# A change to a kernel

A Trainium2 kernel in raw Bass. Each change is traced through the code before it is run; then its result is given, and at the end why.

## The inputs

From the reference program:

~~~python
kernel_name = 'mk_prb_d4_jaxref_r8_c8f0d7'
~~~

The reference program's inputs, by name, type and shape:

~~~text
L0_attn_hidden_states: float32 [4, 1024, 256]
L0_attn_w_qkv: float32 [768, 256]
L0_attn_b_qkv: float32 [768]
L0_ffn_Wsh_up: float32 [2, 256, 128]
L0_ffn_Wsh_down: float32 [2, 128, 256]
L0_ffn_Wrt_up: float32 [16, 256, 128]
L0_ffn_Wrt_down: float32 [16, 128, 256]
L0_ffn_W_router: float32 [256, 16]
L1_attn_wq: float32 [256, 256]
L1_attn_wk: float32 [256, 256]
L1_attn_wv: float32 [256, 256]
L1_attn_wo: float32 [256, 256]
L1_attn_lq1: float32 [32]
L1_attn_lk1: float32 [32]
L1_attn_lq2: float32 [32]
L1_attn_lk2: float32 [32]
L1_ffn_gate_cp: float32 [2033]
L1_ffn_up_cp: float32 [2033]
L1_ffn_down_cp: float32 [2033]
L2_attn_norm1_w: float32 [256]
L2_attn_norm1_b: float32 [256]
L2_attn_norm2_w: float32 [256]
L2_attn_norm2_b: float32 [256]
L2_attn_time_decay: float32 [256]
L2_attn_time_faaaa: float32 [256]
L2_attn_Wr: float32 [256, 256]
L2_attn_Wk: float32 [256, 256]
L2_attn_Wv: float32 [256, 256]
L2_attn_Wo: float32 [256, 256]
L2_attn_time_mix_r: float32 [1, 1, 256]
L2_attn_time_mix_k: float32 [1, 1, 256]
L2_attn_time_mix_v: float32 [1, 1, 256]
L2_attn_Wcr: float32 [256, 256]
L2_attn_Wck: float32 [256, 768]
L2_attn_Wcv: float32 [768, 256]
L2_attn_cm_mix: float32 [1, 1, 256]
L2_ffn_w_gate_up: float32 [2048, 256]
L2_ffn_w_proj: float32 [256, 1024]
L3_attn_w_qkv: float32 [768, 256]
L3_attn_b_qkv: float32 [768]
L3_attn_w_out: float32 [256, 256]
L3_attn_b_out: float32 [256]
L3_ffn_gate_w: float32 [8, 256]
L3_ffn_w_up: float32 [704, 256]
L3_ffn_w_gate: float32 [704, 256]
L3_ffn_w_down: float32 [256, 704]
L3_ffn_up_A: float32 [8, 16, 256]
L3_ffn_up_B: float32 [8, 704, 16]
L3_ffn_gate_A: float32 [8, 16, 256]
L3_ffn_gate_B: float32 [8, 704, 16]
L3_ffn_down_A: float32 [8, 16, 704]
L3_ffn_down_B: float32 [8, 256, 16]
~~~

## The kernel

This version passes the check below. Parts that the changes do not touch are left out, as marked.

~~~python
import concourse.bass as bass
from concourse import mybir
from contextlib import ExitStack, contextmanager
import numpy as np
F32 = mybir.dt.float32
F16 = mybir.dt.float16
BF16 = mybir.dt.bfloat16
F32R = mybir.dt.float32r
U32 = mybir.dt.uint32
ALU = mybir.AluOpType
ACT = mybir.ActivationFunctionType
AX = mybir.AxisListType
RMAX = bass.bass_isa.ReduceOp.max
RADD = bass.bass_isa.ReduceOp.add
B, S, D = 4, 1024, 256
P = 128
H = P // 2
NT = S // P
KD = D // P
CH = 512
NC = S // CH
TC = CH // P
HD = 16
NM = 16
# ... lines 25 to 29 left out
F1 = 1024
F2 = 768
H3, E3, R3 = 704, 8, 16
M3 = -(-H3 // P)
# ... lines 34 to 40 stand in the diff
M_ROW = 48
class Memory:
    pass
@contextmanager
def stage(nc, *names, pool=False):
    with ExitStack() as ctx:
        sems = [ctx.enter_context(nc.semaphore(n)) for n in names]
        with nc.Block(no_gpsimd_drain=not pool) as block:
            yield (block, *sems)
        for s in sems:
            nc.sync.sem_clear(s)
        nc.all_engine_barrier(sem_only=True)
class Steps:
    def __init__(self, engine, sem):
        self.engine, self.sem, self.count = engine, sem, 0
# ... lines 56 to 59 left out
def view(ap, *dims):
    if len(dims) == 1:
# ... lines 62 to 73 stand in the diff
    def take(self, *dims, dtype=F32):
        n = int(np.prod(dims))
        words = n if dtype in (F32, F32R, U32) else -(-n // 2)
        ap = self.tensor[:, self.at:self.at + words]
        self.at += words
        assert self.at <= self.tensor.shape[1], self.at
        return view(ap if dtype == ap.dtype else ap.bitcast(dtype), *dims)
def rows(dram, p=P):
    return dram.rearrange("(k p) n -> p k n", p=p)
def setup_constants(nc, m, io):
    with stage(nc, "cleared", "selected", "psum_cleared", "tables_in", pool=True) as (block, cleared, selected, psum_cleared, tables_in):
# ... lines 85 to 118 left out
        def _(dve):
            dve.memset(m.ps[:, :, :], 0.0).then_inc(psum_cleared, 1)
            dve.wait_ge(selected, 1)
            dve.tensor_copy(m.ident_h[:, :], m.ident[:, :])
# ... lines 123 to 141 stand in the diff
        @block.scalar
        def _(act):
            for dst, src in pairs[1::2]:
                act.dma_start(dst, src).then_inc(weights_in, 16)
            for dst, src in later[1::2]:
# ... lines 147 to 154 stand in the diff
        (self.src_in, self.stats, self.std_in, self.std_done, self.rstd_in, self.normed, self.turned,
         self.stored) = sems
# ... lines 157 to 160 left out
    def vector(self, dve):
        src = self.src
# ... lines 163 to 169 stand in the diff
            dve.wait_ge(self.stats, t + 1)
# ... lines 171 to 176 left out
        for t in range(NT):
# ... lines 178 to 185 stand in the diff
            for k in range(KD):
                at = (2 * k + t % 2) * P
                last = pe.transpose(self.m.ps[:, self.bank + t // 2, at:at + P], self.dst[:, t, k * P:(k + 1) * P],
                                    self.m.ident[:, :])
# ... lines 190 to 199 stand in the diff
            act.wait_ge(self.turned, 2 * (i + 1))
            cols = slice(2 * i * P, 2 * (i + 1) * P)
            pair = m.ps[:, self.bank + i, :].rearrange("p (k n) -> p k n", k=KD)
            if self.scale_w is None:
                act.activation(self.dst_t[:, :, cols], pair, ACT.Identity).then_inc(self.stored, 1)
            else:
# ... lines 206 to 208 left out
                last.then_inc(self.stored, 1)
def normalise(nc, m, src, dst, dst_t, **options):
    with stage(nc, *Normalisation.SEMAPHORES) as (block, *sems):
        norm = Normalisation(m, src, dst, dst_t, sems, **options)
        @block.vector
        def _(dve):
            norm.vector(dve)
        @block.tensor
        def _(pe):
            norm.tensor(pe)
# ... lines 219 to 229 stand in the diff
        def _(dve):
            first.vector(dve)
            second.vector(dve)
        @block.tensor
        def _(pe):
            first.tensor(pe)
            second.tensor(pe)
        @block.scalar
        def _(act):
            first.scalar(act)
            second.scalar(act)
# ... lines 241 to 247 stand in the diff
    def sums(t):
# ... lines 249 to 255 left out
    else:
        cos, sin = ([v.rearrange("p (h c) -> p h c", c=HD)] * NT for v in table)
    names = ["proj", "taken", "steps", "pool_done", "rotated", "hi", "stacked", "turned", "stored", "cleared",
# ... lines 259 to 265 stand in the diff
        def _(pe):
            def turn(t):
                pe.wait_ge(stacked, 2 * (t + 1))
                if t >= 2:
                    pe.wait_ge(stored, t - 1)
# ... lines 271 to 277 left out
            for t in range(NT):
                if t >= 2:
                    pe.wait_ge(taken, 2 * (t - 1))
                pe.wait_ge(norm.stored, t // 2 + 1)
                if t == 2:
                    pe.wait_ge(norm.stored, NT // 2)
# ... lines 284 to 341 left out
            def store(t):
                act.wait_ge(turned, t + 1)
                b0 = 4 + 2 * (t % 2)
                act.activation(a.qk_t[:, :, :, t * P:(t + 1) * P].rearrange("p n j c -> p j n c"),
                               m.ps[:, b0:b0 + 2, :].bitcast(F16).rearrange("p j (n c) -> p j n c", c=P),
                               ACT.Copy).then_inc(stored, 1)
# ... lines 348 to 390 left out
class MaximumPass:
    SEMAPHORES = ("score_pair_in", "score_pair_out", "max_steps", "max_split", "max_rows_set_0", "max_rows_set_1")
    def __init__(self, m, a, sems):
        self.m, self.a, self.maps = m, a, 4
# ... lines 395 to 426 left out
        before = [i for i in range(n) if self.banks[i] == self.banks[n]]
# ... lines 428 to 435 left out
        _, g, j, qt, c = self.items[n]
# ... lines 437 to 462 left out
    def vector_item(self, dve, n):
        a, out = self.a, self.pair_banks(n)
        dve.wait_ge(self.pair_in, n + 1)
        if self.items[n][0] == "turn":
            g = self.items[n][1]
            if g >= 2:
                dve.wait_ge(self.rows_set[g % 2], 16 * self.maps * (g // 2))
# ... lines 470 to 472 left out
        _, g, j, qt, c = self.items[n]
# ... lines 474 to 481 left out
    def sync_rows(self, sp):
        for n, item in enumerate(self.items):
            if item[0] == "turn":
                g = item[1]
                sp.wait_ge(self.pair_out, n + 1)
                for h in range(self.maps):
                    r0 = M_ROW + 64 * (h % 2)
                    sp.dma_start(self.a.q[r0:r0 + 2, (g * self.maps + h) // 2, :],
# ... lines 490 to 496 stand in the diff
    units = [(c, g, kt) for c in range(NC) for g in range(groups) for kt in range(TC * (c + 1))]
    n_units = len(units)
    last_of = [max(n for n, u in enumerate(units) if u[:2] == (c, g)) for c in range(NC) for g in range(groups)]
# ... lines 500 to 510 left out
    def project_bank(t):
        return 3 if t < TC else 2 + t % 2
    def on_diagonal(n):
        return units[n][2] // TC == units[n][0]
    def first_query(n):
        c, g, kt = units[n]
        return max(kt * P, c * CH) - c * CH
    diagonals = [sum(on_diagonal(i) for i in range(n)) for n in range(n_units + 1)]
# ... lines 519 to 533 stand in the diff
                n, j = divmod(v, pairs)
# ... lines 535 to 544 left out
            def values(n):
# ... lines 546 to 548 left out
                pe.wait_ge(exped, pairs * (n + 1))
                if on_diagonal(n):
                    pe.wait_ge(masked, pairs * diagonals[n + 1])
                if kt == 0 and unit >= 2:
                    pe.wait_ge(evac, unit - 1)
# ... lines 554 to 608 left out
            pe.wait_ge(exped, n_units * pairs)
# ... lines 610 to 613 left out
        def _(act):
            for v in range(pairs * n_units):
                n = v // pairs
                q0 = first_query(n)
                act.wait_ge(scored, v + 1)
                if v >= ring:
                    act.wait_ge(summed, (v - ring) // pairs + 1)
                b = 4 + 2 * (v % 2)
                act.activation(a.p[:, v % ring, :, q0:CH], m.ps[:, b:b + 2, q0:CH], ACT.Exp,
                               scale=HD ** -0.5).then_inc(exped, 1)
        @block.vector
        def _(dve):
            step = Steps(dve, steps)
# ... lines 627 to 634 stand in the diff
                    dve.wait_ge(projected, t - 1)
                dve.tensor_copy(a.yt[:, t % 2, :], m.ps[:, project_bank(t), 0:D]).then_inc(y_stored, 1)
            def give(t, half):
# ... lines 638 to 643 left out
                heads = CH // width
# ... lines 645 to 647 left out
                if maps == 4:
                    y3 = y.rearrange("p (h c) -> p h c", c=HD)
                    step(dve.reciprocal(r, sums[:, :, HD]))
                    dve.tensor_tensor(y3, sums[:, :, 0:HD], r.unsqueeze(2).broadcast_to([P, NM, HD]),
# ... lines 652 to 658 stand in the diff
                    r2 = r.rearrange("p (h s) -> p h s", s=2)
                    y3 = y.rearrange("p (h c) -> p h c", c=vd)
# ... lines 661 to 667 left out
            def finish(piece, t, half):
                if piece == "turn":
                    give(t, half)
                if piece == "back":
# ... lines 672 to 678 stand in the diff
                dve.tensor_copy(a.o[:, unit % places, :], m.ps[:, unit % 2, :]).then_inc(evac, 1)
            for block in range(n_blocks + lag):
                for v in range(2 * block, 2 * block + 2) if block < n_blocks else ():
                    n = v // pairs
                    q0 = first_query(n)
                    if on_diagonal(n):
                        dve.wait_ge(exped, v + 1)
                        diag = a.p[:, v % ring, :, q0:q0 + P]
# ... lines 687 to 693 stand in the diff
                for half in range(halves if piece == "turn" else 1):
                    finish(piece, TC + j, half)
def attention_memory(m, ar, heads, vd, groups, ring):
# ... lines 697 to 713 left out
    pre = Arena(ar.tensor, base)
    a.qk = pre.take(3, 512)
    a.t1 = pre.take(2, 512)
    a.t2 = pre.take(2, 512)
    a.qs = pre.take(2, NM * 64, dtype=F16)
# ... lines 719 to 725 stand in the diff
def gated_memory(data, parts):
    f = Memory()
    ar = Arena(data)
    f.inter = ar.take(3, CH)
    f.gate = ar.take(2, CH)
    ar = Arena(parts)
# ... lines 732 to 738 stand in the diff
               "downed", "added", "steps", "sumsq", "ms_in", "rms_done", pool=rms) as \
            (block, x_high, x_low, upped, silued, gated, high, low, square_even, square_odd, summed,
             downed, added, steps, sumsq, ms_in, rms_done):
        ms, root, inv = (m.small[:, i * NT:(i + 1) * NT] for i in range(3))
        def sums(c):
            return m.ps[:, 0 if c == NC - 1 else 7, 0:TC]
# ... lines 745 to 750 stand in the diff
                c, i = divmod(n, ni)
# ... lines 752 to 823 left out
        def _(dve):
# ... lines 825 to 836 left out
            def mean_squares(c):
                cols = slice(c * TC, (c + 1) * TC)
                dve.wait_ge(sumsq, c + 1)
                dve.tensor_scalar(ms[:, cols], sums(c), 1.0 / F1, RMS_EPS, ALU.mult, ALU.add).then_inc(ms_in, 1)
                dve.wait_ge(rms_done, c + 1)
                step(dve.reciprocal(inv[:, cols], root[:, cols]))
            def add(c):
                for j in range(TC):
                    t = c * TC + j
# ... lines 846 to 855 stand in the diff
                dve.wait_ge(upped, 2 * n + 2)
# ... lines 857 to 899 left out
class Routing:
    SEMAPHORES = ("logits", "route_steps", "shifted", "exped")
    PARTS = 4
    def __init__(self, m, f, w_router, sems):
        self.m, self.f, self.w_router = m, f, w_router
        self.logits, self.steps, self.shifted, self.exped = sems
# ... lines 906 to 915 left out
    def vector(self, dve, part):
# ... lines 917 to 941 left out
        if part == 3:
# ... lines 943 to 945 left out
                                      ALU.is_equal, ALU.mult).then_inc(self.steps, 1)
# ... lines 947 to 953 stand in the diff
    with stage(nc, "upped", "gelued", "downed", "added", *MaximumPass.SEMAPHORES, *Routing.SEMAPHORES) as \
            (block, upped, gelued, downed, added, *sems):
        mp = MaximumPass(m, a, sems[:n_max])
        routing = Routing(m, f, w_router, sems[n_max:])
# ... lines 958 to 963 left out
        def _(pe):
            def down(n, j):
# ... lines 966 to 969 left out
                if j % 2 == 0 and n >= 1:
                    pe.wait_ge(added, u - TC + 2)
# ... lines 972 to 976 left out
            pe.wait_ge(*weights)
# ... lines 978 to 995 left out
        def _(act):
            for n in range(units):
                act.wait_ge(upped, n + 1)
                if n >= 3:
                    act.wait_ge(downed, TC // 2 * (n - 2))
                act.activation(f.mid[:, n % 3, :], m.ps[:, n % 2, :], ACT.Gelu).then_inc(gelued, 1)
                if n == 0:
                    routing.scalar(act)
        @block.vector
        def _(dve):
            def add(n, j):
# ... lines 1007 to 1010 left out
                if e >= 1:
                    dve.wait_ge(added, u - TC + 1)
                out = product(n, j)
                if e < E_SH:
                    dve.tensor_tensor(m.acc[:, t, :], out, m.acc[:, t, :], ALU.add).then_inc(added, 1)
                else:
                    dve.scalar_tensor_tensor(m.acc[:, t, :], out, f.gate_w[:, t, e - E_SH:e - E_SH + 1],
                                             m.acc[:, t, :], ALU.mult, ALU.add).then_inc(added, 1)
            mp.vector_start(dve)
            routing.vector(dve, 0)
            for n in range(units + 1):
# ... lines 1022 to 1024 left out
                for j in range(TC):
                    if j == TC // 2:
                        mp.vector_share(dve, (n, 1))
                    if n >= 1:
# ... lines 1029 to 1034 stand in the diff
    with stage(nc, "windows_in", "basis_in_0", "basis_in_1", "formed", "steps", "turned", "stored", "split",
               pool=True) as \
# ... lines 1037 to 1040 left out
        tiles = [("gu", t) for t in range(nt)] + [("d", t) for t in range(nt)]
        units = []
        for n, (kind, t) in enumerate(tiles):
# ... lines 1044 to 1050 left out
        def _(sp):
            for i, win in enumerate((io.win_gate, io.win_up)):
                sp.dma_start(f.win[:, i, :, :], rows(win)).then_inc(windows_in, 16)
            for h in range(KD):
                sp.dma_start(f.win[:, 2, 4 * h:4 * h + 4, :],
                             io.win_down.rearrange("(h p c) s -> h p c s", p=P, c=4)[h]).then_inc(windows_in, 16)
            for n, (kind, t) in enumerate(tiles):
                if n >= 2:
                    last_use = max(i for i, u in enumerate(units) if u[0] == n - 2)
                    sp.wait_ge(formed, last_use + 1)
# ... lines 1061 to 1078 left out
        def _(pe):
            for i in range(len(units)):
                pe.wait_ge(formed, i + 1)
                if i >= 2:
                    pe.wait_ge(stored, 2 * (i - 1))
                for k in range(KD):
                    last = pe.transpose(m.ps[:, i % 2, k * P:(k + 1) * P], f.w[:, i % 2, k * P:(k + 1) * P],
                                        m.ident[:, :])
                last.then_inc(turned, 1)
        @block.scalar
        def _(act):
            for i, (n, win, out) in enumerate(units):
                act.wait_ge(turned, i + 1)
                turned_w = m.ps[:, i % 2, 0:D].rearrange("p (k n) -> p k n", k=KD)
                if i >= 2:
                    act.wait_ge(split, i - 1)
                act.activation(out[0], turned_w, ACT.Copy).then_inc(stored, 1)
                act.activation(f.whole[:, i % 2, :, :], turned_w, ACT.Copy).then_inc(stored, 1)
        @block.gpsimd
        def _(pool):
            for i, (n, win, out) in enumerate(units):
                pool.wait_ge(stored, 2 * (i + 1))
                pool.tensor_tensor(out[1], f.whole[:, i % 2, :, :], out[0].bitcast(F32), ALU.subtract).then_inc(split, 1)
# ... lines 1102 to 1105 left out
        def _(sp):
            for i, src in enumerate((io.lq1, io.lk1, io.lq2, io.lk2)):
                sp.dma_start(f.lqk[:, i, :], src.partition_broadcast(P)).then_inc(lam_in, 16)
        @block.vector
        def _(dve):
            step = Steps(dve, steps)
            dve.wait_ge(lam_in, 64)
            pair = f.lqk[:, :, :].rearrange("p (a b) n -> p a b n", b=2)
            step(dve.tensor_tensor(f.dot[:, :, :], pair[:, :, 0, :], pair[:, :, 1, :], ALU.mult))
            dve.tensor_reduce(m.small[:, 0:2], f.dot[:, :, :], AX.X, ALU.add).then_inc(dots, 1)
            dve.wait_ge(exped, 1)
            step(dve.tensor_tensor(m.lam[:, :], m.small[:, 2:3], m.small[:, 3:4], ALU.subtract))
            dve.tensor_scalar(m.lam[:, :], m.lam[:, :], LAMBDA_INIT, None, ALU.add)
        @block.scalar
        def _(act):
            act.wait_ge(dots, 1)
            act.activation(m.small[:, 2:4], m.small[:, 0:2], ACT.Exp).then_inc(exped, 1)
def ternary_weights(nc, m, f, wgu, wp):
# ... lines 1124 to 1126 left out
    with stage(nc, "steps", "ready", "turned", "stored") as (block, steps, ready, turned, stored):
# ... lines 1128 to 1151 left out
        def _(pe):
            pe.wait_ge(ready, 1)
            for u in range(len(turns) // 4):
                if u >= 4:
                    pe.wait_ge(stored, u - 3)
                for i in range(4):
                    last = pe.transpose(m.ps[:, u % 4, :].bitcast(BF16)[:, i * P:(i + 1) * P], turns[4 * u + i],
                                        m.ident_b[:, :])
                last.then_inc(turned, 1)
        @block.scalar
        def _(act):
            for u in range(len(turns) // 4):
                act.wait_ge(turned, u + 1)
                act.activation(outs[u], m.ps[:, u % 4, :].bitcast(BF16)[:, 0:4 * P].rearrange("p (i n) -> p i n", n=P),
                               ACT.Copy).then_inc(stored, 1)
def time_mix_scalars(nc, m, w, weights):
    with stage(nc, "steps") as (block, steps):
        @block.vector
        def _(dve):
            dve.wait_ge(*weights)
            dve.tensor_scalar(w.omix[:, :, :], w.mix[:, :, :], -1.0, 1.0, ALU.mult, ALU.add)
        @block.scalar
        def _(act):
            act.wait_ge(*weights)
            act.activation(w.decay[:, :], w.td[:, :], ACT.Exp).then_inc(steps, 1)
            act.wait_ge(steps, 1)
            act.activation(w.decay[:, :], w.decay[:, :], ACT.Exp, scale=-1.0)
            act.activation(w.bonus[:, :], w.tf[:, :], ACT.Exp)
def mixed_with_last(dve, step, out, h_t, mix, omix, j):
    for k in range(KD):
        step(dve.tensor_scalar(out[:, k, :], h_t[:, k, 0:S], omix[:, j, k:k + 1], None, ALU.mult))
        ins = dve.scalar_tensor_tensor(out[:, k, :], h_t[:, k, 1:S + 1], mix[:, j, k:k + 1], out[:, k, :],
                                       ALU.mult, ALU.add)
# ... lines 1185 to 1194 stand in the diff
                pe.wait_ge(mixed, n + 1)
# ... lines 1196 to 1215 left out
        def _(act):
            for u in range(4):
                act.wait_ge(proj, u + 1)
                act.activation(f.kk[:, u // 2, (u % 2) * CH:(u % 2 + 1) * CH], m.ps[:, u, :], ACT.Copy).then_inc(k_kept, 1)
            for u in range(4):
                act.wait_ge(proj, 8 + u + 1)
                act.activation(f.rs[:, u // 2, (u % 2) * CH:(u % 2 + 1) * CH], m.ps[:, u, :],
                               ACT.Sigmoid).then_inc(r_kept, 1)
# ... lines 1224 to 1281 left out
        def _(act):
            for n in range(NC * nf):
                act.wait_ge(upped, n + 1)
                act.activation(f.kc[:, n // nf, n % nf, :], m.ps[:, n % 4, :], ACT.Square).then_inc(squared, 1)
            for t in range(NT):
                act.wait_ge(gate_in, t + 1)
                if t >= 2:
                    act.wait_ge(scaled, t - 1)
                act.activation(f.sg[:, t % 2, :], m.ps[:, 4 + t % 2, 0:D], ACT.Sigmoid).then_inc(gated, 1)
# ... lines 1291 to 1302 left out
def route_pairs(nc, m, f, w_gate):
    with stage(nc, "logits", "kept", "steps", "maxes", "maxes_all", "shifted", "exped", "sums", "sums_all",
# ... lines 1305 to 1326 left out
        def _(act):
            act.wait_ge(shifted, 1)
            act.activation(tw, tw, ACT.Exp).then_inc(exped, 1)
            for n in range(8):
                r, kind, c = n // 4, n // 2 % 2, n % 2
                act.wait_ge(turned, n + 1)
                dst = (f.oh, f.wb)[kind]
                act.activation(dst[:, r, c * CH:(c + 1) * CH], m.ps[:, n, :], ACT.Copy)
        @block.gpsimd
        def _(pool):
            pool.wait_ge(maxes, 1)
            pool.partition_all_reduce(f.red_all[:, 0:2], f.red[:, 0:2], P, RMAX).then_inc(maxes_all, 1)
            pool.wait_ge(sums, 1)
            pool.partition_all_reduce(f.red_all[:, 2:4], f.red[:, 2:4], P, RADD).then_inc(sums_all, 1)
        @block.vector
        def _(dve):
# ... lines 1343 to 1360 left out
            dve.tensor_reduce(f.red[:, 2:4], by_slot, AX.X, ALU.add).then_inc(sums, 1)
# ... lines 1362 to 1364 left out
            for r in range(2):
                for t in range(NT):
                    dve.tensor_scalar(f.ohx[:, r, t, :], m.iota_x[:, :], f.idxf[:, t, r:r + 1], 2.0,
# ... lines 1368 to 1374 stand in the diff
             lowered, masked, u_made, downed, added, *max_sems):
        units = NQ * M3
        tiles = QT // P
# ... lines 1378 to 1411 left out
                        mp.tensor_share(pe, ("first", n))
# ... lines 1413 to 1466 left out
        def _(act):
            def silu(n, r):
                act.wait_ge((firsts, seconds)[r], n + 1)
                if n >= 1:
                    act.wait_ge(gated, 2 * (n - 1) + r + 1)
                act.activation(f.s[:, r, :], part(n, 0), ACT.Silu).then_inc(silued, 1)
            for n in range(units):
                silu(n, 0)
                silu(n, 1)
        @block.vector
        def _(dve):
# ... lines 1478 to 1505 left out
            def add(q):
                mp.vector_share(dve, ("down", q))
# ... lines 1508 to 1514 stand in the diff
            low(1)
# ... lines 1516 to 1529 left out
        def _(pool):
            for n in range(units):
# ... lines 1532 to 1539 left out
                pool.tensor_tensor(f.mixed[:, n % MIXED, :], f.h[:, 0, n % 3, :], f.h[:, 1, n % 3, :],
# ... lines 1541 to 1546 stand in the diff
        def sb(name, shape, dt=F32):
# ... lines 1548 to 1554 stand in the diff
        m.mask_row = sb("mask_row", [P, 2, P], BF16)
        m.mask_col = sb("mask_col", [P, 2, P], BF16)
# ... lines 1557 to 1562 left out
        m.small = sb("small", [P, 8 * NM])
        m.norm = sb("norm", [P, 2, 11 * NT])
# ... lines 1565 to 1571 stand in the diff
            with nc.sbuf_tensor(name, [P, words], dt) as tensor:
                yield tensor
        def start(arena):
            ar = Arena(arena)
            m.acc = ar.take(NT, D)
            m.xn_t = ar.take(KD, S)
            return ar
        with place("arena0", ARENA) as arena:
            ar = start(arena)
            wqkv = ar.take(KD, 3 * D)
            bqkv = ar.take(3 * D)
            wup = ar.take(E_SH + E_RT, KD, F0)
            wdown = ar.take(E_SH + E_RT, D)
            wroute = ar.take(KD, E_RT)
# ... lines 1586 to 1594 stand in the diff
            f = Memory()
            ar = Arena(arena, a.free)
# ... lines 1597 to 1599 left out
            f.idx = ar.take(NT, 8, dtype=U32)
# ... lines 1601 to 1609 stand in the diff
            ar = start(arena)
            wqkv = ar.take(KD, 3 * D)
            wo = ar.take(KD, D)
            turn = (ar.take(2 * NM * HD), ar.take(2 * NM * HD))
            ar = Arena(parts)
# ... lines 1615 to 1623 stand in the diff
                f.win = ar.take(3, F1 // P, NSEG)
# ... lines 1625 to 1629 left out
                spline_weights(nc, m, f, io, wg, wu, wd)
                lambda_scalar(nc, m, f, io)
# ... lines 1632 to 1641 stand in the diff
            ar = start(arena)
# ... lines 1643 to 1658 left out
            with place("making2", rest) as making:
# ... lines 1660 to 1667 left out
                f.thr = ar.take(ng)
# ... lines 1669 to 1675 stand in the diff
            with nc.Fori(0, B) as b:
                with place("mixes2", rest) as data:
# ... lines 1678 to 1684 left out
                    f.kk = ar.take(KD, S)
                    f.st = ar.take(KD, S)
# ... lines 1687 to 1694 stand in the diff
                    f = gated_memory(data, parts)
# ... lines 1696 to 1705 stand in the diff
            bo = ar.take(D)
# ... lines 1707 to 1715 left out
            early = [(wqkv, rows(io.w_qkv3)), (bqkv, io.b_qkv3.partition_broadcast(P)), (wo, rows(io.w_out3)),
                     (bo, io.b_out3.partition_broadcast(P)), (w.route, rows(io.route3))]
            late = [(w.up, rows(io.up3)), (w.gate, rows(io.gate3)), (w.down, rows(io.down3)),
# ... lines 1719 to 1729 stand in the diff
            f.top = ar.take(NT, 8)
# ... lines 1731 to 1745 left out
            f.mixed = ar.take(MIXED, QT)
# ... lines 1747 to 1760 stand in the diff
    cos, sin = np.cos(ang).astype(np.float32), np.sin(ang).astype(np.float32)
    return (np.ascontiguousarray(np.concatenate([cos, cos], 1)),
            np.ascontiguousarray(np.concatenate([-sign * sin, sign * sin], 1)))
def spline_grid(n_ctrl):
# ... lines 1765 to 1769 left out
    parts = [0.5 * (-f + 2 * f ** 2 - f ** 3), 0.5 * (2 - 5 * f ** 2 + 3 * f ** 3),
             0.5 * (f + 4 * f ** 2 - 3 * f ** 3), 0.5 * (-f ** 2 + f ** 3)]
# ... lines 1772 to 1776 left out
    return window, basis.astype(np.float32)
# ... lines 1778 to 1784 stand in the diff
    o["b_qkv0"] = t(v["L0_attn_b_qkv"][order])
# ... lines 1786 to 1789 left out
    o["cos1"], o["sin1"] = (np.tile(np.repeat(x, 2, axis=0).ravel(), 2) for x in rotation_tables(-1.0, NM // 2))
# ... lines 1791 to 1827 left out
def kernel(**inputs):
# ... lines 1829 to 1832 left out
    io = Memory()
    io.__dict__.update({n: nc.dram_tensor(n, a.shape, mybir.dt.from_np(a.dtype), kind="ExternalInput").ap()
# ... lines 1835 to 1839 left out
~~~

## The check

Each version is built for the chip and then run in the instruction-level simulator with its race detector on. The run must end, and the outputs must be finite and agree with the reference within bounds. A version can fail by a data race, a semaphore race, a deadlock, NaN or inf, wrong values, a read of memory that it has not written, or a refusal by the build. The simulator fills memory that was never written with NaN and refuses most reads of bytes that still belong to an earlier tile.

## Change 1, to the kernel above

~~~diff
--- before.py
+++ after.py
@@ -34,7 +34,7 @@
 LAMBDA_INIT = 0.2
 NSEG = 6
 GROUP = 64
-ARENA = 43440
+ARENA = 49584
 QT = 256
 NQ = S // QT
 MIXED = M3 + 4
@@ -62,12 +62,16 @@
         return ap
     names = " ".join(f"d{i}" for i in range(len(dims)))
     return ap.rearrange(f"p ({names}) -> p {names}", **{f"d{i}": n for i, n in enumerate(dims)})
-def sum_so_far(m, batch, t):
-    return sum_place(m, batch if m.acc is None else None, t)
-def sum_place(m, batch, t):
-    if batch is None:
-        return m.acc[:, t, :]
-    return m.x[:, bass.ds(batch * NT + t, 1), :].rearrange("p a c -> p (a c)")
+def tiles_of(dram):
+    return dram.rearrange("b (t p) n -> p (b t) n", p=P)
+def fetch_next(sp, m, src, batch):
+    sp.sem_clear(m.x_in)
+    sp.sem_clear(m.stored)
+    sp.dma_start(m.x[:, :, :], tiles_of(src)[:, bass.ds(batch * NT + NT, NT), :]).then_inc(m.x_in, 16)
+def store_sums(sp, m, dst, batch, added):
+    for t in range(0, NT, TC):
+        sp.wait_ge(added, t + TC)
+        sp.dma_start(tiles_of(dst)[:, bass.ds(batch * NT + t, TC), :], m.acc[:, t:t + TC, :]).then_inc(m.stored, 16)
 class Arena:
     def __init__(self, tensor, start=0):
         self.tensor, self.at = tensor, start
@@ -123,19 +127,25 @@
             dve.tensor_copy(m.ident_b[:, :], m.ident[:, :])
         @block.sync
         def _(sp):
-            sp.dma_start(m.x[:, 0:NT, :], rows(io.x[0])).then_inc(tables_in, 16)
-            n = 1
+            sp.dma_start(m.x[:, :, :], rows(io.x[0])).then_inc(m.x_in, 16)
+            for c in range(NC):
+                sp.dma_start(m.sums[B, c * CH:(c + 1) * CH, :], io.x[B, c * CH:(c + 1) * CH, :]).then_inc(m.stored, 16)
+            n = 0
             for i, (cos, sin) in enumerate(((io.cos0, io.sin0), (io.cos3, io.sin3))):
                 sp.dma_start(m.cos[:, i, :, :], rows(cos)).then_inc(tables_in, 16)
                 sp.dma_start(m.sin[:, i, :, :], rows(sin)).then_inc(tables_in, 16)
                 n += 2
             sp.wait_ge(tables_in, 16 * n)
-def load_weights(nc, pairs, later=(), later_in=None):
+def load_weights(nc, m, pairs, later=(), later_in=None, fetch=None):
     with stage(nc, "weights_in") as (block, weights_in):
         @block.sync
         def _(sp):
             for dst, src in pairs[0::2]:
                 sp.dma_start(dst, src).then_inc(weights_in, 16)
+            if fetch is not None:
+                sp.wait_ge(m.x_in, 16)
+                sp.sem_clear(m.x_in)
+                sp.dma_start(m.x[:, :, :], rows(fetch[0])).then_inc(m.x_in, 16)
             for dst, src in later[0::2]:
                 sp.dma_start(dst, src).then_inc(later_in, 16)
             sp.wait_ge(weights_in, 16 * len(pairs))
@@ -147,8 +157,8 @@
                 act.dma_start(dst, src).then_inc(later_in, 16)
 class Normalisation:
     SEMAPHORES = ("src_in", "stats", "std_in", "std_done", "rstd_in", "normed", "tile_turned", "pair_stored")
-    def __init__(self, m, src, dst, dst_t, sems, xload=None, bias=None, scale_w=None, scale_b=None, after=None):
-        self.m, self.src, self.dst, self.dst_t, self.xload, self.bias = m, src, dst, dst_t, xload, bias
+    def __init__(self, m, src, dst, dst_t, sems, fetched=False, bias=None, scale_w=None, scale_b=None, after=None):
+        self.m, self.src, self.dst, self.dst_t, self.fetched, self.bias = m, src, dst, dst_t, fetched, bias
         self.scale_w, self.scale_b = scale_w, scale_b
         self.after = after
         self.bank = 4 if after is None else 0
@@ -163,7 +173,7 @@
         for t in range(NT):
             if self.after is not None:
                 dve.wait_ge(self.after.normed, t + 1)
-            if self.xload is not None and t % 2 == 0:
+            if self.fetched and t % 2 == 0:
                 dve.wait_ge(self.src_in, t // 2 + 1)
             dve.bn_stats(self.st[:, t, :], src[:, t, :]).then_inc(self.stats, 1)
         for t in range(NT):
@@ -178,8 +188,8 @@
             dve.tensor_scalar(self.dst[:, t, :], src[:, t, :], self.var[:, t, 0:1], self.rstd[:, t:t + 1],
                               ALU.subtract, ALU.mult).then_inc(self.normed, 1)
         if self.bias is not None:
-            dve.tensor_tensor(self.m.x[:, bass.ds(self.xload * NT, NT), :], src[:, :, :],
-                              self.bias[:, :].unsqueeze(1).broadcast_to([P, NT, D]), ALU.add)
+            dve.wait_ge(self.normed, NT)
+            dve.tensor_tensor(src[:, :, :], src[:, :, :], self.bias[:, :].unsqueeze(1).broadcast_to([P, NT, D]), ALU.add)
     def tensor(self, pe):
         for t in range(NT):
             pe.wait_ge(self.normed, t + 1)
@@ -190,10 +200,12 @@
             last.then_inc(self.turned, 1)
     def scalar(self, act):
         m = self.m
-        if self.xload is not None:
+        if self.fetched:
+            act.wait_ge(m.x_in, 16)
             for t in range(0, NT, 2):
-                act.activation(self.src[:, t:t + 2, :], m.x[:, bass.ds(self.xload * NT + t, 2), :],
-                               ACT.Copy).then_inc(self.src_in, 1)
+                if t % TC == 0:
+                    act.wait_ge(m.stored, 16 * (t // TC + 1))
+                act.activation(self.src[:, t:t + 2, :], m.x[:, t:t + 2, :], ACT.Copy).then_inc(self.src_in, 1)
         act.wait_ge(self.std_in, NT + 1)
         act.activation(self.std, self.veps, ACT.Sqrt).then_inc(self.std_done, 1)
         for i in range(NT // 2):
@@ -219,11 +231,11 @@
         @block.scalar
         def _(act):
             norm.scalar(act)
-def normalise_twice(nc, m, f, batch, scale_w, scale_b):
+def normalise_twice(nc, m, f, scale_w, scale_b):
     n = len(Normalisation.SEMAPHORES)
     seconds = [f"second_{name}" for name in Normalisation.SEMAPHORES]
     with stage(nc, *Normalisation.SEMAPHORES, *seconds, pool=True) as (block, *sems):
-        first = Normalisation(m, m.acc, f.xn, m.xn_t, sems[:n], xload=batch)
+        first = Normalisation(m, m.acc, f.xn, m.xn_t, sems[:n], fetched=True)
         second = Normalisation(m, f.xn, f.n, f.h_t[:, :, 1:S + 1], sems[n:], scale_w=scale_w, scale_b=scale_b,
                                after=first)
         @block.vector
@@ -241,7 +253,7 @@
         @block.gpsimd
         def _(pool):
             pool.memset(f.h_t[:, :, 0:1], 0.0)
-def attention_operands(nc, m, a, src, batch, out_bias, wqkv, bias, table, rms, heads, vd):
+def attention_operands(nc, m, a, out_bias, wqkv, bias, table, rms, heads, vd):
     gh = 2 * NM
     behind = 1 if rms else 0
     lag = 2 + behind
@@ -259,7 +271,7 @@
              "rms_in", "rms_std", "squared"]
     with stage(nc, *names, *Normalisation.SEMAPHORES, pool=True) as (block, proj, taken, steps, pool_done, rotated, hi, stacked, turned, stored,
                                cleared, rms_in, rms_std, squared, *norm_sems):
-        norm = Normalisation(m, src, a.xn, m.xn_t, norm_sems, xload=batch, bias=out_bias)
+        norm = Normalisation(m, m.acc, a.xn, m.xn_t, norm_sems, fetched=True, bias=out_bias)
         def slots(stack, buf):
             return stack[:, buf, :].rearrange("p (h s c) -> p h s c", h=NM, c=HD)
         @block.tensor
@@ -490,7 +502,7 @@
                                  self.a.mrow[2 * h:2 * h + 2, g % 2, :]).then_inc(self.rows_set[g % 2], 16)
         for rows_set in self.rows_set:
             sp.wait_ge(rows_set, 16 * NM // 2)
-def attention(nc, m, a, maps, width, wout, out_scale, batch=None, stored=None):
+def attention(nc, m, a, maps, width, wout, out_scale, batch, fetch=None, store=None):
     groups, pairs = NM // maps, maps // 2
     ring = a.p.shape[1]
     lag = 2
@@ -519,15 +531,12 @@
     with stage(nc, "scored", "exped", "masked", "summed", "evac", "turned", "steps", "given", "y_turned", "y_stored",
                "projected", "added") as \
             (block, scored, exped, masked, summed, evac, turned, steps, given, y_turned, y_stored, projected, added):
-        if stored is not None:
-            out, out_stored = stored
-            by_batch = out.rearrange("b (t p) n -> p (b t) n", p=P)
-            @block.sync
-            def _(sp):
-                for t in range(0, NT, TC):
-                    sp.wait_ge(added, t + TC)
-                    tiles = bass.ds(batch * NT + t, TC)
-                    sp.dma_start(by_batch[:, tiles, :], m.x[:, tiles, :]).then_inc(out_stored, 16)
+        @block.sync
+        def _(sp):
+            if fetch is not None:
+                fetch_next(sp, m, fetch, batch)
+            if store is not None:
+                store_sums(sp, m, store, batch, added)
         @block.tensor
         def _(pe):
             def score(v):
@@ -627,8 +636,8 @@
             keep = m.tri[:, :].unsqueeze(1).broadcast_to([P, 2, P])
             def add(t):
                 dve.wait_ge(projected, t + 1)
-                dve.scalar_tensor_tensor(sum_place(m, batch, t), m.ps[:, project_bank(t), D:2 * D], out_scale,
-                                         sum_so_far(m, batch, t), ALU.mult, ALU.add).then_inc(added, 1)
+                dve.scalar_tensor_tensor(m.acc[:, t, :], m.ps[:, project_bank(t), D:2 * D], out_scale, m.acc[:, t, :],
+                                         ALU.mult, ALU.add).then_inc(added, 1)
             def keep_back(t):
                 dve.wait_ge(y_turned, t + 1)
                 if t >= 2:
@@ -652,7 +661,7 @@
                                       ALU.mult).then_inc(given, 1)
                     if wout is None:
                         dve.wait_ge(given, u + 1)
-                        dve.tensor_tensor(sum_place(m, batch, t), m.acc[:, t, :], y, ALU.add).then_inc(added, 1)
+                        dve.tensor_tensor(m.acc[:, t, :], m.acc[:, t, :], y, ALU.add).then_inc(added, 1)
                 else:
                     vd = 2 * HD
                     pair = sums.rearrange("p (h s) c -> p h s c", s=2)
@@ -672,7 +681,7 @@
                     keep_back(t)
                 if piece == "project":
                     add(t)
-            def store(unit):
+            def keep_sums(unit):
                 dve.wait_ge(summed, last_of[unit] + 1)
                 if unit >= places:
                     dve.wait_ge(turned, halves * TC)
@@ -687,7 +696,7 @@
                         dve.tensor_tensor(diag, diag, keep, ALU.min).then_inc(masked, 1)
                 for n in range(per_block * (block - lag), per_block * (block - lag + 1)):
                     if n in last_of:
-                        store(last_of.index(n))
+                        keep_sums(last_of.index(n))
                 if block in finishing:
                     finish(*finishing[block])
             for piece, j in in_a_row:
@@ -719,7 +728,6 @@
     a.ks = pre.take(2, NM * 64, dtype=F16)
     pre = Arena(ar.tensor, key_place)
     a.xn = pre.take(NT, D)
-    a.x_in = pre.take(NT, D)
     return a
 GATED_WORDS = 5 * CH
 FFN_PARTS = 2 * KD * S + 4 * F1 // P * CH
@@ -732,7 +740,7 @@
     f.x = ar.take(2, KD, S, dtype=F32R)
     f.h = ar.take(2, 2, F1 // P, CH, dtype=F32R)
     return f
-def gated_ffn(nc, m, f, wg, wu, wd, rms, batch):
+def gated_ffn(nc, m, f, wg, wu, wd, rms, batch, store):
     ni = F1 // P
     units = NC * ni
     with stage(nc, "x_high", "x_low", "upped", "silued", "gated", "high", "low", "square_even", "square_odd", "summed",
@@ -745,6 +753,9 @@
         def adds(n):
             return (ni - 1) * (n // ni) + n % ni
         products = [(0, 0), (0, 1), (1, 0)][:1 + len(wg)]
+        @block.sync
+        def _(sp):
+            store_sums(sp, m, store, batch, added)
         @block.tensor
         def _(pe):
             def up(n):
@@ -846,10 +857,10 @@
                     dve.wait_ge(downed, t // 2 + 1)
                     out = m.ps[:, 6 + j // 2, (j % 2) * D:(j % 2 + 1) * D]
                     if rms:
-                        dve.scalar_tensor_tensor(sum_place(m, batch, t), out, inv[:, t:t + 1], m.acc[:, t, :],
+                        dve.scalar_tensor_tensor(m.acc[:, t, :], out, inv[:, t:t + 1], m.acc[:, t, :],
                                                  ALU.mult, ALU.add).then_inc(added, 1)
                     else:
-                        dve.tensor_tensor(sum_place(m, batch, t), out, m.acc[:, t, :], ALU.add).then_inc(added, 1)
+                        dve.tensor_tensor(m.acc[:, t, :], out, m.acc[:, t, :], ALU.add).then_inc(added, 1)
             split_x(0)
             for n in range(units):
                 dve.wait_ge(silued, n + 1)
@@ -947,7 +958,7 @@
             step.count += 2 * NT
             dve.wait_ge(self.steps, step.count)
             step(dve.tensor_tensor(f.gate_w[:, :, :], f.gate_w[:, :, :], f.prob[:, :, :], ALU.add))
-def experts(nc, m, f, a, w_router, wup, wdown, weights):
+def experts(nc, m, f, a, w_router, wup, wdown, weights, batch, fetch):
     ne = E_SH + E_RT
     units = NC * ne
     n_max = len(MaximumPass.SEMAPHORES)
@@ -1029,6 +1040,7 @@
                         add(n - 1, j)
         @block.sync
         def _(sp):
+            fetch_next(sp, m, fetch, batch)
             mp.sync_rows(sp)
 def spline_weights(nc, m, f, io, wg, wu, wd):
     nt = F1 // P
@@ -1185,10 +1197,13 @@
         if k == 0:
             step(ins)
     return ins
-def time_mix(nc, m, f, w):
+def time_mix(nc, m, f, w, batch, fetch):
     order = (("k", w.wk, 1), ("v", w.wv, 2), ("r", w.wr, 0))
     with stage(nc, "mixed", "steps", "proj", "k_kept", "kv_made", "r_kept", "wkv", "outed", "added", "summed") as \
             (block, mixed, steps, proj, k_kept, kv_made, r_kept, wkv, outed, added, summed):
+        @block.sync
+        def _(sp):
+            fetch_next(sp, m, fetch, batch)
         @block.tensor
         def _(pe):
             for n, (name, wt, j) in enumerate(order):
@@ -1368,7 +1383,7 @@
                                       ALU.is_equal, ALU.mult).then_inc(spread, 1)
                 for t in range(NT):
                     dve.tensor_copy(f.wx[:, r, t, :], f.tw[:, t, r:r + 1].broadcast_to([P, P])).then_inc(spread, 1)
-def lora_experts(nc, m, f, w, a, batch, weights):
+def lora_experts(nc, m, f, w, a, batch, fetch, weights):
     with stage(nc, "low_in", "low_read", "low_made", "firsts", "seconds", "silued", "gated", "weighted", "mixed",
                "lowered", "masked", "u_made", "downed", "added", *MaximumPass.SEMAPHORES, pool=True) as \
             (block, low_in, low_read, low_made, firsts, seconds, silued, gated, weighted, mixed,
@@ -1508,7 +1523,7 @@
                 dve.wait_ge(downed, q + 1)
                 for j in range(tiles):
                     t = q * tiles + j
-                    dve.tensor_tensor(sum_place(m, batch, t), sum_place(m, batch, t), m.ps[:, 3, j * D:(j + 1) * D],
+                    dve.tensor_tensor(m.acc[:, t, :], m.acc[:, t, :], m.ps[:, 3, j * D:(j + 1) * D],
                                       ALU.add).then_inc(added, 1)
             mp.vector_start(dve)
             low(0)
@@ -1541,6 +1556,7 @@
                                    ALU.add).then_inc(mixed, 1)
         @block.sync
         def _(sp):
+            fetch_next(sp, m, fetch, batch)
             mp.sync_rows(sp)
 def program(nc, io, out):
     with ExitStack() as ctx:
@@ -1548,7 +1564,10 @@
             return ctx.enter_context(nc.sbuf_tensor(name, shape, dt))
         m = Memory()
         m.ps = ctx.enter_context(nc.psum_tensor("ps", [P, 8, CH], F32))
-        m.x = sb("x_all", [P, B * NT, D])
+        m.x = sb("x_next", [P, NT, D])
+        m.sums = nc.dram_tensor("sums", (B + 1, S, D), F32, kind="Internal").ap()
+        m.x_in = ctx.enter_context(nc.semaphore("next_in"))
+        m.stored = ctx.enter_context(nc.semaphore("sums_stored"))
         m.ident = sb("ident", [P, P])
         m.ident_h = sb("ident_h", [P, P], F16)
         m.ident_b = sb("ident_b", [P, P], BF16)
@@ -1565,7 +1584,6 @@
         m.lam = sb("lam", [P, 1])
         setup_constants(nc, m, io)
         late_in = ctx.enter_context(nc.semaphore("late_in"))
-        out_stored = ctx.enter_context(nc.semaphore("out_stored"))
         late_done = 0
         @contextmanager
         def place(name, words, dt=F32):
@@ -1586,9 +1604,8 @@
             early = [(wqkv, rows(io.w_qkv0)), (bqkv, io.b_qkv0.partition_broadcast(P)), (wroute, rows(io.w_router0))]
             late = [*[(wup[:, :, k, :], io.w_up0[:, k * P:(k + 1) * P, :].rearrange("e p n -> p e n"))
                       for k in range(KD)],
-                    (wdown, io.w_down0.rearrange("e p n -> p e n")),
-                    *[(m.x[:, i * NT:(i + 1) * NT, :], rows(io.x[i])) for i in range(1, B)]]
-            load_weights(nc, early, late, late_in)
+                    (wdown, io.w_down0.rearrange("e p n -> p e n"))]
+            load_weights(nc, m, early, late, late_in)
             late_done += 16 * len(late)
             base = ar.at
             a = attention_memory(m, ar, NM, HD, NM // 4, 8)
@@ -1601,9 +1618,9 @@
             f.idxf = ar.take(NT, 8)
             f.mid = ar.take(3, CH)
             with nc.Fori(0, B) as b:
-                attention_operands(nc, m, a, m.acc, b, None, wqkv, bqkv, 0, False, NM, HD)
-                experts(nc, m, f, a, wroute, wup, wdown, (late_in, late_done))
-                attention(nc, m, a, 4, 32, None, 1.0, b)
+                attention_operands(nc, m, a, None, wqkv, bqkv, 0, False, NM, HD)
+                experts(nc, m, f, a, wroute, wup, wdown, (late_in, late_done), b, io.x)
+                attention(nc, m, a, 4, 32, None, 1.0, b, store=m.sums)
         fixed, split = 2 * NT * D + 3 * KD * D + KD * D + 4 * NM * HD, 6 * KD * F1
         rest = ARENA - fixed - split
         with place("arena1", fixed) as arena, place("weight_parts1", split, F32R) as parts:
@@ -1615,9 +1632,9 @@
             wg = [ar.take(KD, F1, dtype=F32R) for _ in range(2)]
             wu = [ar.take(KD, F1, dtype=F32R) for _ in range(2)]
             wd = [ar.take(F1 // P, D, dtype=F32R) for _ in range(2)]
-            load_weights(nc, [(wqkv[:, :, j * D:(j + 1) * D], rows(w)) for j, w in
+            load_weights(nc, m, [(wqkv[:, :, j * D:(j + 1) * D], rows(w)) for j, w in
                               enumerate((io.wq1, io.wk1, io.wv1))] + [(wo, rows(io.wo1)),
-                              (turn[0], io.cos1.partition_broadcast(P)), (turn[1], io.sin1.partition_broadcast(P))])
+                              (turn[0], io.cos1.partition_broadcast(P)), (turn[1], io.sin1.partition_broadcast(P))], fetch=m.sums)
             with place("making1", rest) as making:
                 f = Memory()
                 ar = Arena(making)
@@ -1632,10 +1649,10 @@
             with nc.Fori(0, B) as b:
                 with place("attention1", rest) as data:
                     a = attention_memory(m, Arena(data), NM // 2, 2 * HD, NM // 2, 6)
-                    attention_operands(nc, m, a, m.acc, b, None, wqkv, None, turn, True, NM // 2, 2 * HD)
-                    attention(nc, m, a, 2, 64, wo, 1.0 - LAMBDA_INIT)
+                    attention_operands(nc, m, a, None, wqkv, None, turn, True, NM // 2, 2 * HD)
+                    attention(nc, m, a, 2, 64, wo, 1.0 - LAMBDA_INIT, b, fetch=m.sums)
                 with place("ffn1", rest - FFN_PARTS) as data, place("ffn_parts1", FFN_PARTS, F32R) as parts:
-                    gated_ffn(nc, m, gated_memory(data, parts), wg, wu, wd, False, b)
+                    gated_ffn(nc, m, gated_memory(data, parts), wg, wu, wd, False, b, m.sums)
         fixed, split = 12000, 3 * KD * F1
         rest = ARENA - fixed - split
         with place("arena2", fixed) as arena, place("weights2", split, F32R) as parts:
@@ -1669,7 +1686,7 @@
                 f.sc = ar.take(ng, dtype=BF16)
                 early = [(f.raw[:, 0:n_gu].rearrange("p (t n) -> p t n", n=D), rows(io.w_gate_up)),
                          (f.raw[:, n_gu:n_gu + n_p].rearrange("p (t n) -> p t n", n=F1), rows(io.w_proj))]
-                load_weights(nc, early, late, late_in)
+                load_weights(nc, m, early, late, late_in, fetch=m.sums)
                 late_done += 16 * len(late)
                 ternary_weights(nc, m, f, wgu, wp)
             time_mix_scalars(nc, m, w, (late_in, late_done))
@@ -1687,8 +1704,8 @@
                     f.kc = Arena(data, 2 * NT * D + KD * (S + 1) + KD * S).take(NC, F2 // P, CH)
                     f.sg = Arena(data).take(2, D)
                     f.tmp = Arena(data, 2 * D).take(D)
-                    normalise_twice(nc, m, f, b, w.n1w, w.n1b)
-                    time_mix(nc, m, f, w)
+                    normalise_twice(nc, m, f, w.n1w, w.n1b)
+                    time_mix(nc, m, f, w, b, m.sums)
                     normalise(nc, m, f.xn, f.n, f.h_t[:, :, 1:S + 1], scale_w=w.n2w, scale_b=w.n2b)
                     channel_mix(nc, m, f, w)
                 with place("ffn2", rest - FFN_PARTS) as data, place("ffn_parts2", FFN_PARTS, F32R) as parts:
@@ -1696,10 +1713,9 @@
                     ar = Arena(data, GATED_WORDS)
                     f.acc = ar.take(NC, CH)
                     f.sq = ar.take(2, CH)
-                    gated_ffn(nc, m, f, [wgu[:, :, 0:F1]], [wgu[:, :, F1:2 * F1]], [wp], True, b)
+                    gated_ffn(nc, m, f, [wgu[:, :, 0:F1]], [wgu[:, :, F1:2 * F1]], [wp], True, b, m.sums)
         with place("arena3", ARENA) as arena:
-            ar = Arena(arena)
-            m.xn_t = ar.take(KD, S)
+            ar = start(arena)
             wqkv = ar.take(KD, 3 * D)
             bqkv = ar.take(3 * D)
             wo = ar.take(KD, D)
@@ -1719,11 +1735,10 @@
                     (w.a[:, :, 0:P], rows(io.up_a)), (w.a[:, :, P:2 * P], rows(io.gate_a)),
                     (w.b[:, 0, :], io.up_b), (w.b[:, 1, :], io.gate_b), (w.da, rows(io.down_a)),
                     (w.db, io.down_b)]
-            load_weights(nc, early, late, late_in)
+            load_weights(nc, m, early, late, late_in, fetch=m.sums)
             late_done += 16 * len(late)
             base = ar.at
             a = attention_memory(m, ar, NM, HD, NM // 4, 8)
-            m.acc = None
             f = Memory()
             ar = Arena(arena, a.free)
             f.lg = ar.take(NT, E3)
@@ -1747,14 +1762,14 @@
             f.uu = ar.take(QT)
             f.u = ar.take(2, QT)
             with nc.Fori(0, B) as b:
-                attention_operands(nc, m, a, a.x_in, b, bo, wqkv, bqkv, 1, False, NM, HD)
+                attention_operands(nc, m, a, bo, wqkv, bqkv, 1, False, NM, HD)
                 route_pairs(nc, m, f, w.route)
-                lora_experts(nc, m, f, w, a, b, (late_in, late_done))
-                attention(nc, m, a, 4, 32, wo, 1.0, b, (out, out_stored))
+                lora_experts(nc, m, f, w, a, b, m.sums, (late_in, late_done))
+                attention(nc, m, a, 4, 32, wo, 1.0, b, store=out)
         with nc.Block() as block:
             @block.sync
             def _(sp):
-                sp.wait_ge(out_stored, 16 * B * NC)
+                sp.wait_ge(m.stored, 16 * NC)
 def rotation_tables(sign, n):
     inv = 1.0 / 10000.0 ** (np.arange(0, HD, 2, dtype=np.float32) / HD)
     ang = np.arange(n, dtype=np.float32)[:, None] * inv[None, :].astype(np.float32)
@@ -1778,7 +1793,8 @@
 def lay_out(v):
     v = {k: np.asarray(x) for k, x in v.items()}
     t = np.ascontiguousarray
-    o = {"x": v["L0_attn_hidden_states"]}
+    x = v["L0_attn_hidden_states"]
+    o = {"x": np.concatenate([x, np.zeros_like(x[:1])])}
     h = np.arange(NM)[:, None] * 3 * HD + np.arange(HD)[None, :]
     order = np.concatenate([(h + j * HD).ravel() for j in range(3)])
     o["w_qkv0"] = t(v["L0_attn_w_qkv"][order].T)
~~~

### Trace

1. The hunks, in order.
- ARENA goes from 43440 to 49584 words.
- `sum_place` and `sum_so_far` go. `tiles_of`, `fetch_next` and `store_sums` arrive, using `m.x_in` and `m.stored`.
- Setup loads `m.x` with `x[0]` on `x_in` and copies `io.x[B]` to `m.sums[B]` by two DMAs on `stored`; `tables_in` loses one DMA.
- `load_weights` gains `m` and `fetch`.
- Normalisation takes `fetched`. ACT waits for `x_in` and `stored`, then copies `m.x` to `m.acc`. The bias is added in place after a `normed` wait.
- `normalise_twice` and `attention_operands` lose their batch and source arguments.
- `attention` fetches and stores on SP, and its sums go to `m.acc`. The helper `store` becomes `keep_sums`.
- `a.x_in` goes.
- `gated_ffn` stores on SP. `experts`, `time_mix` and `lora_experts` fetch on SP.
- `m.x` shrinks to NT tiles; DRAM `sums` of B+1 batches and two lasting semaphores arrive; `out_stored` goes.
- The layer calls change. Arena 3 takes `m.acc`. The last wait is on `m.stored`. Input `x` gains a zero batch.

2. Space. `x_all` was 32*256 = 8192 words a partition; `x_next` is 8*256 = 2048. That frees 6144 words, or 24576 bytes. ARENA grows by 49584-43440 = 6144 words. The net is zero bytes. Arena 3 gains `m.acc` of 2048 words from `ar = start(arena)`, within the 6144 added. `a.x_in` was the last take in its overlay, so no later place moves. Space closes evenly.

3. Are the fetch indices in range? `bass.ds(batch * NT + NT, NT)` gives tiles 8..15 at b=0, 16..23 at b=1 and 32..39 at b=3. Both `io.x` and `sums` have 5*8 = 40 tiles: `np.concatenate([x, np.zeros_like(x[:1])])` makes the one, `(B + 1, S, D)` the other. The last trip reads `sums[4]`, which setup writes. Shapes match: [128, 8, 256] on both sides, and [128, 4, 256] for a store.

4. Is `sums[b+1]` complete when read? In layer 0, batch b stores `sums[b]`, and batch b+1's ACT waits up to `16 * (4 // 4 + 1)` = 32. So `sums[0..2]` have landed by the end of layer 0, and `load_weights` reads only `sums[0]`. Batch 3's store is met by the wait to 32 in the next layer's first normalisation. The fetch that reads `sums[3]` comes at b=2 of that layer. DRAM order through the totals of 32 closes.

5. Is `m.x` reused safely? `fetch_next` runs in a stage after the normalisation. The copies out of `m.x` raise `src_in`, DVE waits for all four, and the stage ends with `all_engine_barrier`. At a layer change `sp.wait_ge(m.x_in, 16)` precedes the clear and the new DMA, so the unused b=3 fetch has landed first. Only one DMA at a time raises `x_in`, so that wait has one meaning.

6. Are the clears in `fetch_next` ordered? The last wait on `stored` is ACT's for 32, in the preceding normalisation stage, which completes both DMAs before the barrier. SP clears after it, and new stores come later on SP. In `experts` the clear of b=0 drops setup's 32 after ACT has waited for it. The clears close.

7. The bias in place: `dve.wait_ge(self.normed, NT)` with eight increments, one for each `tensor_scalar` that reads `src`. The wait covers those reads, and `m.acc` next gets a write in a later stage. The statistics were read earlier still. Operands are SBUF on DVE, all fp32: legal.

8. The store's own input: `sp.wait_ge(added, t + TC)` is 4, then 8. The adds run on DVE in tile order in the printed lines of `gated_ffn` and are single-engine increments, so four of them cover tiles 0..3. In layer 0 `u` and `t` of the `give` piece stand in left-out lines, so the order of its tiles is not shown; the passing version also stored by `added` in layer 3.

9. The reuse of `m.acc`, the tight place. Stores are left in flight past the stage, both on one semaphore: t=0 sends tiles 0..3 with +16 on `m.stored`, t=4 sends tiles 4..7 with +16 on `m.stored`. The next normalisation's ACT does `act.wait_ge(m.stored, 16 * (t // TC + 1))`: at t=0 it waits for 16, at t=2 for nothing, at t=4 for 32, at t=6 for nothing. Can 16 be reached without the first DMA's completion? Nothing in SP waits between the two DMAs except `added`. The Trainium skill's DMA page says each engine posts its own +1, completion is not FIFO per issuing engine, and two DMAs in flight on one semaphore can fill each other's count. So 16 may be nine from the first and seven from the second, or all sixteen from the second.

10. Does anything before that wait complete either DMA? After the store SP goes to the stage's `sem_clear` lines and the barrier, neither of which waits for `m.stored`. ACT's wait for 16 is the first one. So at b=1 the copy into `m.acc[0:2]` may run while the first store still reads those tiles.

11. At b=0, setup sends two DRAM copies with +16 each and waits only for `tables_in`, 16*4 = 64. `load_weights` waits for `weights_in`. The first `attention_operands` then waits for `m.stored` at 16. No bytes clash there, since these copies do not read `m.acc`. Elsewhere the printed code keeps in-flight DMAs apart by name, `rows_set[g % 2]` and `basis_in_0`, `basis_in_1`, or waits for the whole sum, `lam_in` at 64. The intermediate 16 here is of another kind.

12. Other places, briefly. The end waits for `16 * NC` = 32, a full sum. `time_mix` and `gated_ffn` gain sync blocks of their own, and none is printed there before. No circular wait appears: `store_sums` needs only `added`, and the fetch needs nothing.

13. Weighing. Space, indices, clears and fetch order hold. The wait for `m.stored` at 16 with two stores in flight raising it is ambiguous on every schedule; the wait itself is met first at batch 0 of layer 0. The overwrite of `m.acc` under a store is its later consequence and is only possible. The forecast is a semaphore race, reported at the first normalisation's wait for 16; the doubt is whether the detector takes two DMAs of one queue as ordered.

Verdict before the run: it fails with a semaphore race (chance of passing: 17 in 100).

### Result

The version failed with a semaphore race.

~~~text
SemaphoreRace: Activation (I-560) waits for semaphore $101 sums_stored >= 16, which can be met by SP (I-2552) (incremented it to 16) and also by SP (I-2560) (incremented it to 32): on hardware the wait may pass after either.
~~~

## Trying a fix

Step 9 found this. Activation I-560 is the `t == 0` wait on `$101 sums_stored` for 16; SP's I-2552 and I-2560 are the two `stored` DMAs. One wait for the full 32, before any copy, covers setup's pair and every `store_sums` pair that a later normalisation meets.

~~~diff
--- before.py
+++ after.py
@@ -203,7 +203,6 @@
         if self.fetched:
             act.wait_ge(m.x_in, 16)
+            act.wait_ge(m.stored, 16 * NC)
             for t in range(0, NT, 2):
-                if t % TC == 0:
-                    act.wait_ge(m.stored, 16 * (t // TC + 1))
                 act.activation(self.src[:, t:t + 2, :], m.x[:, t:t + 2, :], ACT.Copy).then_inc(self.src_in, 1)
         act.wait_ge(self.std_in, NT + 1)
~~~

Each batch raises `m.stored` by exactly 16 * NC = 32 after the last clear, so the wait needs both DMAs and has one meaning. The copies into `m.acc` follow it. SP's stores never depend on this later wait, so no cycle arises, and space is unchanged. The remaining risk is a fault hidden behind the first report: the order of adds in left-out lines, the in-place bias, or stores still in flight when one arena gives way to the next. Chance of passing: 83 in 100.

The patched version passed the check.

The pass confirms the cause: with one wait for 32, both DMAs have landed before ACT first writes `m.acc`, in the simulator, since the patched version was not run on a chip. This cures the fault. It gives up an overlap: the copies of tiles 0..3 now also wait for the store of tiles 4..7. The closing wait for `16 * NC` was already a full sum, and the printed code shows no other place to mend.

## Why change 1 failed

The rule comes from the message and from the Trainium skill's DMA page: completion is not FIFO per issuing engine, and two DMAs in flight on one semaphore can fill each other's count. Before the change, each batch had its own tiles of `m.x`, layer 3 stored from those, and the single wait was for the full `16 * B * NC`.

A chip could be harmed: ACT's copy into `m.acc` could overwrite tiles 0..3 while their store still reads them, leaving wrong sums in DRAM.

The trace in hindsight. Step 9 decided it, and step 10 carried it to the stores. One part of step 9 goes too far: "all sixteen from the second". By the Trainium skill's DMA page the increment is a strongly ordered write, which lands after every earlier write from its engine. Both stores span 128 partitions and so run on the same 16 engines, and on each engine the first store's increment lands before the second's. A mix such as nine and seven remains possible, and is enough for the fault.

Recounted: 6144 words freed and added, tiles 32..39 of 40, totals of 32, `tables_in` at 64. Step 13 places the first meeting at batch 0 of layer 0, where step 11 has the setup copies. The message does not show that pair: its SP ids lie far above ACT's, so the reported pair is likely the stores in the loop, which first meet that wait at batch 1. The message does not name the lines.

Step 8 rested on left-out lines for the tile order. The result settles step 13's doubt for this pair: the detector does not take the increments of these two stores of one queue as ordered. The patched version, with the same space, indices and fetches, supports steps 2 to 7 in the simulator.

To carry over. When a change leaves several DMAs in flight on one semaphore and a later wait uses an intermediate multiple of 16, check whether another of those DMAs can supply part of the count. An intermediate count is safe where each increment that it leaves out is ordered after the wait, or after the increments that it counts. Where neither holds, wait for the full sum or give each DMA its own semaphore.
